# A change to a kernel

A Trainium2 kernel in raw Bass. Each change is traced through the code before it is run; then its result is given, and at the end why.

## The inputs

From the reference program:

~~~python
kernel_name = 'mk_seq_preln_d4_jaxref_r8_82fd76'
~~~

The reference program's inputs, by name, type and shape:

~~~text
L0_attn_x: float32 [2, 1024, 256]
L0_attn_Wq: float32 [256, 256]
L0_attn_bq: float32 [256]
L0_attn_Wk: float32 [256, 256]
L0_attn_bk: float32 [256]
L0_attn_Wv: float32 [256, 256]
L0_attn_bv: float32 [256]
L0_attn_Wo: float32 [256, 256]
L0_attn_bo: float32 [256]
L0_ffn_in_gamma: float32 [256]
L0_ffn_in_beta: float32 [256]
L0_ffn_agg_w: float32 [256, 256]
L0_ffn_agg_b: float32 [256]
L0_ffn_pn_gamma: float32 [256]
L0_ffn_pn_beta: float32 [256]
L0_ffn_d1_w: float32 [256, 1024]
L0_ffn_d1_b: float32 [1024]
L0_ffn_d2_w: float32 [1024, 256]
L0_ffn_d2_b: float32 [256]
L0_ffn_bc_w: float32 [256, 256]
L0_ffn_bc_b: float32 [256]
L0_ffn_gate_w: float32 [256, 256]
L0_ffn_gate_b: float32 [256]
L0_ffn_out_gamma: float32 [256]
L0_ffn_out_beta: float32 [256]
L1_attn_Wq: bfloat16 [4, 256, 256]
L1_attn_bq: bfloat16 [4, 256]
L1_attn_Wk: bfloat16 [4, 256, 256]
L1_attn_bk: bfloat16 [4, 256]
L1_attn_Wv: bfloat16 [4, 256, 256]
L1_attn_bv: bfloat16 [4, 256]
L1_attn_Wo: bfloat16 [4, 256, 256]
L1_attn_bo: bfloat16 [4, 256]
L1_ffn_w_norm: float32 [256]
L1_ffn_w_router: float32 [256, 32]
L1_ffn_w_gate: float32 [32, 256, 176]
L1_ffn_w_up: float32 [32, 256, 176]
L1_ffn_w_down: float32 [32, 176, 256]
L1_ffn_sw_gate: float32 [256, 704]
L1_ffn_sw_up: float32 [256, 704]
L1_ffn_sw_down: float32 [704, 256]
L1_ffn_w_shared_gate: float32 [256, 1]
L2_attn_ln_w: float32 [256]
L2_attn_ln_b: float32 [256]
L2_attn_in_proj_w: float32 [1288, 256]
L2_attn_dt_bias: float32 [8]
L2_attn_A_log: float32 [8]
L2_attn_Dp: float32 [8]
L2_attn_norm_w: float32 [512]
L2_attn_out_proj_w: float32 [256, 512]
L2_attn_fc1_w: float32 [1024, 256]
L2_attn_fc1_b: float32 [1024]
L2_attn_fc2_w: float32 [256, 1024]
L2_attn_fc2_b: float32 [256]
L2_ffn_gate_w: float32 [8, 256]
L2_ffn_expert_gate: float32 [8, 176, 256]
L2_ffn_expert_up: float32 [8, 176, 256]
L2_ffn_expert_down: float32 [8, 256, 176]
L2_ffn_shared_gate: float32 [352, 256]
L2_ffn_shared_up: float32 [352, 256]
L2_ffn_shared_down: float32 [256, 352]
L3_attn_w_qkvz: float32 [8192, 256]
L3_attn_w_ba: float32 [64, 256]
L3_attn_conv_w: float32 [6144, 1, 4]
L3_attn_A_log: float32 [32]
L3_attn_dt_bias: float32 [32]
L3_attn_norm_weight: float32 [64]
L3_attn_w_out: float32 [256, 2048]
L3_ffn_w_gate_up: float32 [2048, 256]
L3_ffn_w_proj: float32 [256, 1024]
~~~

## The kernel

This version passes the check below. Parts that the changes do not touch are left out, as marked.

~~~python
import numpy as np
from contextlib import ExitStack
import concourse.bass as bass
from concourse import mybir
FIRST_STAGE, LAST_STAGE = 0, 7
F32 = mybir.dt.float32
BF16 = mybir.dt.bfloat16
I32 = mybir.dt.int32
U32 = mybir.dt.uint32
ALU = mybir.AluOpType
ACT = mybir.ActivationFunctionType
AX = mybir.AxisListType
P = 128
B, S, H = 2, 1024, 256
T = B * S
NT = T // P
KC = H // P
BANK = 512
class Core:
    def __init__(self, nc, es, dram):
        self.nc, self.dram = nc, dram
        sb = lambda name, shape, dt=F32: es.enter_context(nc.sbuf_tensor(name, shape, dt))
        self.x = sb("x_resid", [P, NT, H])
        self.h = sb("h_norm", [P, NT, H])
        self.hT = sb("h_normT", [P, KC, T])
# ... lines 26 to 32 stand in the diff
    def __enter__(self):
        self.es.__enter__()
# ... lines 35 to 41 left out
    def sb(self, name, shape, dt=F32):
        return self.es.enter_context(self.nc.sbuf_tensor(f"{self.tag}_{name}", shape, dt))
    def sem(self, name):
        self.sems.append(self.nc.alloc_semaphore(f"{self.tag}_{name}"))
        return self.sems[-1]
    def block(self):
        return self.es.enter_context(self.nc.Block())
# ... lines 49 to 60 stand in the diff
            pool.memset(core.ones[:], 1.0)
            for i, v in enumerate((1e-5, 1e-6, float(np.finfo(np.float32).eps), 1.0)):
                pool.memset(core.eps[:, i:i + 1], v)
            pool.wait_ge(filled, 1)
            pool.affine_select(out=core.ident[:], in_=core.ident[:], compare_op=ALU.not_equal, fill=1.0,
                               base=0, pattern=[[-1, P]], channel_multiplier=1).then_inc(shaped, 1)
            pool.wait_ge(shaped, 1)
def store(core):
    nc = core.nc
    with Phase(core, "out") as ph:
        stored = ph.sem("stored")
        block = ph.block()
        @block.sync
        def _(sp):
            sp.dma_start(core.dram["out"], core.x[:]).then_inc(stored, 16)
            sp.wait_ge(stored, 16)
# ... lines 77 to 96 stand in the diff
            for t in range(NT):
                dve.tensor_scalar(core.h[:, t, :], core.x[:, t, :], mv[:, t, 0:1], rstd[:, t:t + 1],
                                  ALU.subtract, ALU.mult).then_inc(h_ready, 1)
        @block.scalar
        def _(act):
            act.wait_ge(mv_ready, NT)
            act.activation(std[:], mv[:, :, 1], ACT.Sqrt, bias=core.eps[:, 0:1]).then_inc(std_ready, 1)
            for u in range(NT // 2):
                act.wait_ge(turned, u + 1)
                act.activation(core.hT[:, :, u * 2 * P:(u + 1) * 2 * P],
                               core.ps[:, u % 4, :].rearrange("p (k n) -> p k n", k=KC), ACT.Copy).then_inc(copied, 1)
        @block.tensor
        def _(pe):
            for u in range(NT // 2):
                if u >= 4:
                    pe.wait_ge(copied, u - 3)
                pe.wait_ge(h_ready, 2 * u + 2)
                for k in range(KC):
                    for j in range(2):
                        c = k * 2 * P + j * P
                        last = pe.transpose(core.ps[:, u % 4, c:c + P], core.h[:, 2 * u + j, k * P:(k + 1) * P],
                                            core.ident[:])
                last.then_inc(turned, 1)
# ... lines 120 to 123 left out
NQ = S // P
def attention0(core):
    nc, ps, hT, dram = core.nc, core.ps, core.hT, core.dram
    with Phase(core, "a0") as ph:
# ... lines 128 to 140 left out
        mx = ph.sb("mx", [P, B * NQ, 2, NH0])
# ... lines 142 to 147 left out
        names = ("const", "const2", "wload0", "wload1", "wvload", "zero", "idb", "proj", "rotd", "qr", "kr", "qb", "kzd", "vproj", "vd", "smax", "mxd", "topd",
                 "filled", "freed", "sc", "pr", "pv", "ocop", "yout", "xadd")
        (const, const2, wload0, wload1, wvload, zeroed, idb, proj, rotd, q_ready, k_ready, qb_ready, kz_ready, vproj, v_done, smax, mx_ready, top_ready,
         filled, freed, scores, probs, pv_done, o_copied, y_done, x_added) = (
            ph.sem(n) for n in names)
        block = ph.block()
# ... lines 154 to 196 left out
        def _(sp):
            sp.dma_start(wqk[:, 0], dram["a0_wqk"][:, 0]).then_inc(wload0, 16)
            for dst, name in ((bqk, "a0_bqk"), (cos, "a0_cos"), (sin, "a0_sin"), (par, "a0_par")):
                sp.dma_start(dst[:], dram[name]).then_inc(const, 16)
            sp.dma_start(wqk[:, 1], dram["a0_wqk"][:, 1]).then_inc(wload1, 16)
            sp.dma_start(wv[:], dram["a0_wv"]).then_inc(wvload, 16)
            for dst, name in ((bv, "a0_bv"), (gather, "a0_gather"), (spread, "a0_spread"), (pick, "a0_pick"), (wo, "a0_wo")):
                sp.dma_start(dst[:], dram[name]).then_inc(const2, 16)
# ... lines 205 to 408 left out
        def _(dve):
# ... lines 410 to 433 left out
            def tops(u):
                b, f, qb = units[u]
                qs = slice(b * NQ + 4 * qb, b * NQ + 4 * qb + 4)
# ... lines 437 to 440 left out
            for n, (u, p, qt, part, sg) in enumerate(spans):
# ... lines 442 to 444 left out
                dve.tensor_reduce(mx[:, b * NQ + qt, part, m:m + 5:4], ps[:, 2 * (n % 3):2 * (n % 3) + 2, 0:k1 - k0], AX.X,
# ... lines 446 to 456 left out
            def held():
                nonlocal ring, fills
                fills += 1
                dve.wait_ge(filled, fills)
# ... lines 461 to 469 left out
            def visit(n):
                if n - 1 in ends:
                    turned(later[n - 1][0])
                if n < len(later):
# ... lines 474 to 476 left out
                    for j in range(2):
                        m = 2 * f + p + 4 * (2 * sg + j)
                        dve.tensor_reduce(mx[:, b * NQ + qt, part, m:m + 1], ps[:, bank(), 0:k1 - k0], AX.X, ALU.max).then_inc(freed, 1)
# ... lines 480 to 498 left out
                visit(2 * n + 1)
# ... lines 500 to 505 stand in the diff
    bqk = np.zeros((P, HF0, 4), np.float32)
# ... lines 507 to 509 left out
    for f in range(HF0):
        rows = slice(f * P, (f + 1) * P)
        for c, (w, bias) in enumerate((("Wq", "bq"), ("Wk", "bk"))):
            w, bias = a["L0_attn_" + w], a["L0_attn_" + bias]
            for s, order in enumerate((np.arange(H), swap)):
                wqk[:, f, :, 2 * c + s, :] = w[order[rows]].T.reshape(KC, P, P).transpose(1, 0, 2)
                bqk[:, f, 2 * c + s] = bias[order[rows]]
# ... lines 517 to 534 left out
class Chain:
    def __init__(self, eng, sem, base=0):
        self.eng, self.sem, self.base, self.n = eng, sem, base, 0
    def link(self, ins):
        self.n += 1
        ins.then_inc(self.sem, 1)
        self.eng.wait_ge(self.sem, self.base + self.n)
# ... lines 542 to 544 left out
def thought0(core):
    nc, ps, hT, dram = core.nc, core.ps, core.hT, core.dram
    with Phase(core, "f0") as ph:
        agg, bc, gate_w = (ph.sb(n, [P, KC, H]) for n in ("agg", "bc", "gate_w"))
# ... lines 549 to 556 left out
        mean, std, rstd = (ph.sb(n, [P, B]) for n in ("mean", "std", "rstd"))
        a1, g1 = ph.sb("a1", [P, MC0, B]), ph.sb("g1", [P, MC0, B])
        rep, bcast = ph.sb("rep", [P, KC, B, P]), ph.sb("bcast", [P, B, H])
# ... lines 560 to 568 stand in the diff
        chain = ps[:, 4, :]
        SUM, VAR, LIN = chain[:, 0:B], ps[:, 5, 0:B], ps[:, 6, 0:MC0 * B].rearrange("p (m b) -> p m b", b=B)
# ... lines 571 to 573 left out
        def _(sp):
            for dst, name in ((cols, "f0_cols"), (agg, "f0_agg"), (gate_w, "f0_gate_w")):
                sp.dma_start(dst[:], dram[name]).then_inc(load_first, 16)
            for dst, name in ((d1, "f0_d1"), (d2, "f0_d2"), (bc, "f0_bc"), (bc_b, "f0_bc_b"), (gate_b, "f0_row_gate_b"), (out_g, "f0_row_g"), (out_b, "f0_row_b")):
                src = dram[name]
                if name.startswith("f0_row"):
                    src = src.broadcast_to([P, H])
                sp.dma_start(dst[:], src).then_inc(load, 16)
        @block.tensor
        def _(pe):
            pe.wait_ge(load_first, 16 * 3)
# ... lines 585 to 628 left out
            for b in range(B):
                dst = chain[:, b * H:(b + 1) * H]
                for k in range(KC):
                    pe.matmul(dst, rep[:, k, b, :], bc[:, k, :], start=(k == 0), stop=False)
# ... lines 633 to 635 left out
        def _(act):
# ... lines 637 to 641 left out
            act.activation(std[:], VAR, ACT.Sqrt, bias=core.eps[:, 1:2], scale=1.0 / H).then_inc(std_ready, 1)
            with act.Fori(0, STEPS0) as s:
                act.wait_ge(var_sum, s + 2)
                act.activation(std[:], VAR, ACT.Sqrt, bias=core.eps[:, 1:2], scale=1.0 / H).then_inc(std_ready, 1)
# ... lines 646 to 651 left out
            for c in range(4):
                if c == 1:
                    act.wait_ge(bc_done, 1)
                    act.activation(bcast[:], chain.rearrange("p (b n) -> p b n", b=B), ACT.Copy).then_inc(bc_ready, 1)
                act.wait_ge(biased, 4 * c + 4)
                act.activation(gate[:, 4 * c:4 * c + 4, :], gate[:, 4 * c:4 * c + 4, :], ACT.Sigmoid).then_inc(sig, 1)
            for b in range(B):
                act.wait_ge(aggr, (b + 1) * HALF)
                act.activation(so[:, b * HALF:(b + 1) * HALF], mv[:, b * HALF:(b + 1) * HALF, 1], ACT.Sqrt,
                               bias=core.eps[:, 1:2]).then_inc(so_ready, 1)
        @block.vector
        def _(dve):
            dve.wait_ge(load_first, 16 * 3)
            def norm_t(own, n, v, g, b):
# ... lines 666 to 669 left out
                dve.wait_ge(std_ready, n + 1)
                own.link(dve.reciprocal(rstd[:], std[:]))
                own.link(dve.tensor_tensor(cen[:], cen[:], over(rstd[:]), ALU.mult))
                own.link(dve.tensor_tensor(cen[:], cen[:], both(g), ALU.mult))
                dve.tensor_tensor(t[:], cen[:], both(b), ALU.add).then_inc(t_ready, 1)
            own = Chain(dve, dve_own)
# ... lines 676 to 679 left out
            with dve.Fori(0, STEPS0) as s:
                own = Chain(dve, dve_own, 5 + 6 * s)
# ... lines 682 to 694 left out
            own = Chain(dve, dve_own, 5 + 6 * STEPS0)
            def rows_own(b):
                dve.wait_ge(bc_ready, 1)
                dve.wait_ge(sig, 2 * b + 2)
# ... lines 699 to 704 left out
            def moments_own(b):
                for n in range(b * HALF, (b + 1) * HALF):
                    i = n - b * HALF
                    if i < ON_POOL:
                        dve.wait_ge(o_ready, b * ON_POOL + i + 1)
                    dve.bn_stats(stats[:, n, :], o[:, n, :]).then_inc(stat, 1)
                for n in range(b * HALF, (b + 1) * HALF):
                    dve.wait_ge(stat, n + 1)
                    dve.bn_aggr(mv[:, n, :], stats[:, n, :]).then_inc(aggr, 1)
            def finish(b):
                tiles = range(b * HALF, (b + 1) * HALF)
                dve.wait_ge(aggr, (b + 1) * HALF)
                for n in tiles:
                    dve.scalar_tensor_tensor(out=o[:, n, :], in0=o[:, n, :], scalar=mv[:, n, 0:1], in1=out_g[:], op0=ALU.subtract,
                                             op1=ALU.mult).then_inc(norm, 1)
                dve.wait_ge(so_ready, b + 1)
                own.link(dve.reciprocal(ro[:, b * HALF:(b + 1) * HALF], so[:, b * HALF:(b + 1) * HALF]))
# ... lines 722 to 735 stand in the diff
            for n in range(NT):
                pool.tensor_tensor(core.x[:, n, :], core.x[:, n, :], out_b[:], ALU.add)
            for n in range(NT):
                pool.wait_ge(gated, n + 1)
                pool.tensor_tensor(gate[:, n, :], gate[:, n, :], gate_b[:], ALU.add).then_inc(biased, 1)
            pool.wait_ge(bc_ready, 1)
            own = Chain(pool, pool_own)
            for b in range(B):
                for n in range(b * HALF, b * HALF + ON_POOL):
                    pool.wait_ge(sig, n // 4 + 1)
                    own.link(pool.tensor_tensor(o[:, n, :], gate[:, n, :], bcast[:, b, :], ALU.mult))
                    pool.tensor_tensor(o[:, n, :], o[:, n, :], core.h[:, n, :], ALU.add).then_inc(o_ready, 1)
# ... lines 748 to 763 left out
def attention1(core):
    nc, ps, hT, dram = core.nc, core.ps, core.hT, core.dram
    with Phase(core, "a1") as ph:
# ... lines 767 to 773 left out
        probT = ph.sb("probT", [P, 2, NQ, BANK])
        nmax, nbias, rs, rinv = (ph.sb(n, [P, 2]) for n in ("nmax", "nbias", "rs", "rinv"))
        (load0, load, w_ready, wqk_done, wqk_ready, wvo_done, wvo_ready, vec_done, vec_ready, q_done, q_ready, v_done, v_ready, s_done,
         own_dve, nb_ready, p_ready, pn_ready, turned, pT_ready, o_done, o_ready, y_done, x_added) = (ph.sem(n) for n in (
             "load0", "load", "w", "wqk_done", "wqk", "wvo_done", "wvo", "vec_done", "vec", "q_done", "q", "v_done", "v", "s_done",
             "own_dve", "nb", "p", "pn", "turned", "pT", "o_done", "o", "y", "x_added"))
        ternary = Quantize3(core, ph)
        assert NQ3 == LAYERS1 and LAYERS1 % 2 == 0
        block = ph.block()
# ... lines 783 to 787 left out
        def _(sp):
            sp.dma_start(b16[:, 0:LAYERS1], dram["a1_b"]).then_inc(load0, 16)
            sp.dma_start(w16[:, 0], dram["a1_w"][:, 0]).then_inc(load0, 16)
            sp.dma_start(w16[:, 1:LAYERS1], dram["a1_w"][:, 1:]).then_inc(load, 16)
            ternary.transfers(sp)
        @block.tensor
        def _(pe):
# ... lines 795 to 811 left out
            def weighted(l, blk):
                b = blk * QB // NQ
                pe.wait_ge(pT_ready, 2 * NT * l + 2 * QB * (blk + 1))
                for m in range(KC):
                    if blk >= 1:
                        pe.wait_ge(o_ready, 8 * l + 2 * blk + m - 1)
# ... lines 818 to 821 left out
            def layer(l, xT):
                pe.wait_ge(wqk_ready, l + 1)
                for n, (m, tb) in enumerate(QBLOCKS):
# ... lines 825 to 830 left out
                    if m == 0 and tb == T // BANK - 1 and l > 0:
                        pe.wait_ge(o_ready, 8 * l)
# ... lines 833 to 875 left out
            pe.wait_ge(o_ready, 8 * LAYERS1)
            for u in range(NT // 2):
                if u >= 4:
                    pe.wait_ge(x_added, u - 3)
# ... lines 880 to 886 left out
        def _(act):
# ... lines 888 to 890 left out
            def output(l, s, blk):
                for m in range(KC):
                    act.wait_ge(o_done, 8 * l + 2 * blk + m + 1)
                    act.activation(flow[s][1][:, m, blk * BANK:(blk + 1) * BANK], ps[:, 6 + m, :], ACT.Identity,
                                   bias=bvo[:, s, m:m + 1]).then_inc(o_ready, 1)
# ... lines 896 to 924 left out
        def _(dve):
# ... lines 926 to 969 left out
                layer(l, l % 2)
            for u in range(NT // 2):
# ... lines 972 to 977 stand in the diff
    return {"a1_w": np.stack([np.stack([k_major(w[l]) for w in ws], 1) for l in range(LAYERS1)], 1),
            "a1_b": np.stack([np.stack([as_cols(b[l]) for b in bs], 1) for l in range(LAYERS1)], 1)}
E1, TOP1, F1, CAP1 = 32, 4, 176, 128
# ... lines 981 to 986 left out
def experts1(core):
    nc = core.nc
    with Phase(core, "m1") as outer:
        wv = outer.sb("wv", [P, TOP1, NT])
        gidx = outer.sb("gidx", [P, TOP1, NT], I32)
# ... lines 992 to 999 left out
def shared_rows(pe, core, blocks, sgu, sd, hid, gu, hid_ready, down, x_added):
    ps, hT = core.ps, core.hT
    for b, tb in enumerate(blocks):
# ... lines 1003 to 1012 left out
        for j in range(4):
            if b >= 1 and j % 2 == 0:
                pe.wait_ge(x_added, 4 * b + j - 2)
# ... lines 1016 to 1027 left out
def route1(core, rows_in, wv, gidx, sgu, sd, sgate, wgu, wd):
    nc, ps, hT, dram, x1 = core.nc, core.ps, core.hT, core.dram, core.h
    with Phase(core, "r1") as ph:
        wn, wr = ph.sb("wn", [P, H]), ph.sb("wr", [P, KC, E1 + 1])
        before, base = ph.sb("before", [P, P]), ph.sb("base", [P, E1])
        four_t, zero = ph.sb("four_t", [P, NT]), ph.sb("zero", [P, 2048])
        ss, std, rstd = ph.sb("ss", [P, NT]), ph.sb("std", [P, NT]), ph.sb("rstd", [P, NT])
        squares = hT[:].rearrange("p k n -> p (k n)")
        pad = E1 + TOP1
# ... lines 1037 to 1043 left out
        prod, got = ph.sb("prod", [P, NT, E1]), ph.sb("got", [P, TOP1, 3, NT])
        sidx = ph.sb("sidx", [P, TOP1, NT], I32)
        silu, hid = ph.sb("silu", [P, 3, BANK]), ph.sb("hid", [P, 2, SC, BANK])
        (load, zeroed, zero_put, consts, x_h, ss_ready, std_ready, x1_ready, turned, hT_ready, logit, ex_in, ex_ready,
         own_dve, mask_ready, counted, routed, scattered, gu, silu_ready, hid_ready, down, x_added, sg_ready, groups) = (
            ph.sem(n) for n in ("load", "zeroed", "zero_put", "consts", "x_h", "ss", "std", "x1", "turned", "hT", "logit", "ex_in",
                                "ex", "own_dve", "mask", "counted", "routed", "scattered", "gu", "silu", "hid", "down",
                                "x_added", "sg", "groups"))
        block = ph.block()
        NTB = T // BANK
        HALF = NT // 2
# ... lines 1055 to 1057 left out
        def _(sp):
            sp.dma_start(wn[:], dram["m1_wn"].broadcast_to([P, H])).then_inc(load, 16)
            for dst, name in ((wr, "m1_wr"), (sgu, "m1_sgu"), (sd, "m1_sd")):
                sp.dma_start(dst[:], dram[name]).then_inc(load, 16)
            sp.wait_ge(zeroed, 1)
            for i in range(4):
                sp.dma_start(rows_in.rearrange("(p r) n -> p (r n)", p=P)[:, i * 2048:(i + 1) * 2048],
                             zero[:]).then_inc(zero_put, 16)
            for g in range(2):
                sp.dma_start(wgu[:, g], dram["m1_wgu"][g].rearrange("p e k n -> p (e k n)")).then_inc(groups, 16)
                sp.dma_start(wd[:, g], dram["m1_wd"][g].rearrange("p e k n -> p (e k n)")).then_inc(groups, 16)
            sp.wait_ge(groups, 16 * 4)
# ... lines 1070 to 1209 left out
def expert_rows1(core, rows_in, rows_out, wgu, wd):
    nc, ps, dram = core.nc, core.ps, core.dram
    with Phase(core, "e1") as ph:
# ... lines 1213 to 1215 left out
        loaded = [ph.sem("loaded0"), ph.sem("loaded1")]
        y_free = [ph.sem("y_free0"), ph.sem("y_free1")]
        turned, xT_ready, gu, silu_ready, hid_ready, down, y_ready = (
            ph.sem(n) for n in ("turned", "xT", "gu", "silu", "hid", "down", "y"))
        block = ph.block()
# ... lines 1221 to 1224 left out
        def _(sp):
            def one(ap, g, dims):
                return ap[bass.ds(g, 1)].rearrange(f"o p {dims} -> (o p) {dims}")
            for s in range(2):
                sp.dma_start(xe[:, s], one(xin, s, "e n")).then_inc(loaded[s], 16)
            with sp.Fori(1, NG // 2) as i:
                for s in range(2):
                    g = 2 * i + s
                    sp.wait_ge(down, g - 1)
                    sp.dma_start(wgu[:, s], one(dram["m1_wgu"], g, "e k n")).then_inc(loaded[s], 16)
                    sp.dma_start(wd[:, s], one(dram["m1_wd"], g, "e k n")).then_inc(loaded[s], 16)
                    sp.dma_start(xe[:, s], one(xin, g, "e n")).then_inc(loaded[s], 16)
        @block.tensor
        def _(pe):
            with pe.Fori(0, NG // 2) as i:
                for s in range(2):
                    n = 2 * i + s
                    pe.wait_ge(loaded[s], 48 * i + 16)
# ... lines 1243 to 1285 left out
        def _(dve):
            with dve.Fori(0, NG // 2) as i:
                for s in range(2):
                    n = 2 * i + s
                    for b in range(2):
                        dve.wait_ge(turned, 2 * n + b + 1)
                        dve.tensor_copy(xeT[:, 2 * b:2 * b + 2].rearrange("p e k n -> p (e k n)"), ps[:, b, :]).then_inc(xT_ready, 1)
                    for e in range(EG):
                        dve.wait_ge(silu_ready, EG * n + e + 1)
                        dve.tensor_tensor(hid[:, e, :, :], ps[0:FH1, 2 + e, 2 * P:4 * P].rearrange("p (q n) -> p q n", q=2),
                                          silu[:, e, :, :], ALU.mult).then_inc(hid_ready, 1)
def combine1(core, rows_out, wv, gidx, sgu, sd, sgate):
    nc, ps = core.nc, core.ps
    RING = 8
    with Phase(core, "c1") as ph:
        row = ph.sb("row", [P, RING, H])
        silu, hid = ph.sb("silu", [P, 3, BANK]), ph.sb("hid", [P, 2, SC, BANK])
        fetched = [ph.sem(f"fetched{i}") for i in range(RING)]
        added, gu, silu_ready, hid_ready, down, x_added = (ph.sem(n) for n in ("added", "gu", "silu", "hid", "down", "x_added"))
        block = ph.block()
# ... lines 1306 to 1308 left out
        def _(pool):
            for n in range(NT * TOP1):
                t, r = n // TOP1, n % TOP1
                if n >= RING:
                    pool.wait_ge(added, n - RING + 1)
                pool.indirect_dma_start(out=row[:, n % RING, :], out_offset=None, in_=rows_out,
                                        in_offset=bass.IndirectOffsetOnAxis(ap=gidx[:, r, t:t + 1], axis=0),
                                        bounds_check=E1 * CAP1 - 1, oob_is_err=False).then_inc(fetched[n % RING], 16)
        @block.tensor
        def _(pe):
            shared_rows(pe, core, blocks, sgu, sd, hid, gu, hid_ready, down, x_added)
        @block.scalar
        def _(act):
            shared_silu(act, core, silu, gu, hid_ready, silu_ready)
        @block.vector
        def _(dve):
            def add_rows(t):
# ... lines 1326 to 1337 stand in the diff
                    dve.wait_ge(silu_ready, n + 1)
                    dve.tensor_tensor(hid[0:SM[c], b, c, :], ps[0:SM[c], 2 * (n % 3) + 1, :], silu[0:SM[c], n % 3, :],
                                      ALU.mult).then_inc(hid_ready, 1)
                    add_rows(n)
                for j in range(4):
                    t = 4 * tb + j
                    dve.wait_ge(down, 2 * b + j // 2 + 1)
                    dve.scalar_tensor_tensor(out=core.x[:, t, :], in0=ps[:, 6 + j // 2, (j % 2) * H:(j % 2 + 1) * H],
                                             scalar=sgate[:, t:t + 1], in1=core.x[:, t, :], op0=ALU.mult,
# ... lines 1347 to 1352 stand in the diff
    sd = np.zeros((P, SC, H), np.float32)
    for c, m in enumerate(SM):
# ... lines 1355 to 1369 left out
def affine_norm2(core):
    nc, ps, dram, h = core.nc, core.ps, core.dram, core.h
    with Phase(core, "n2") as ph:
        w, b = ph.sb("w", [P, H]), ph.sb("b", [P, H])
        stats, mv = ph.sb("stats", [P, NT, 6]), ph.sb("mv", [P, NT, 2])
        std, rstd = ph.sb("std", [P, NT]), ph.sb("rstd", [P, NT])
        load, stat, aggr, std_ready, own_dve, x_h, centred, scaled, h_ready, turned, copied = (
            ph.sem(n) for n in ("load", "stat", "aggr", "std", "own_dve", "x_h", "centred", "scaled", "h", "turned", "copied"))
        block = ph.block()
        @block.sync
        def _(sp):
            sp.dma_start(w[:], dram["s2_ln_w"].broadcast_to([P, H])).then_inc(load, 16)
            sp.dma_start(b[:], dram["s2_ln_b"].broadcast_to([P, H])).then_inc(load, 16)
        @block.gpsimd
        def _(pool):
            for t in range(NT):
                pool.tensor_tensor(core.x[:, t, :], core.x[:, t, :], h[:, t, :], ALU.add).then_inc(x_h, 1)
        @block.vector
        def _(dve):
            own = Chain(dve, own_dve)
            for t in range(NT):
                dve.bn_stats(stats[:, t, :], h[:, t, :]).then_inc(stat, 1)
            for t in range(NT):
                dve.wait_ge(stat, t + 1)
                dve.bn_aggr(mv[:, t, :], stats[:, t, :]).then_inc(aggr, 1)
            dve.wait_ge(std_ready, 1)
            own.link(dve.reciprocal(rstd[:], std[:]))
            dve.wait_ge(load, 32)
            for t in range(NT + 2):
                if t < NT:
                    dve.wait_ge(x_h, t + 1)
                    dve.tensor_scalar(h[:, t, :], h[:, t, :], mv[:, t, 0:1], rstd[:, t:t + 1], ALU.subtract,
# ... lines 1402 to 1409 left out
        def _(act):
            act.wait_ge(aggr, NT)
            act.activation(std[:], mv[:, :, 1], ACT.Sqrt, bias=core.eps[:, 0:1]).then_inc(std_ready, 1)
            for u in range(NT // 2):
                act.wait_ge(turned, u + 1)
                act.activation(core.hT[:, :, u * 2 * P:(u + 1) * 2 * P],
                               ps[:, u % 4, :].rearrange("p (k n) -> p k n", k=KC), ACT.Copy).then_inc(copied, 1)
        @block.tensor
        def _(pe):
            for u in range(NT // 2):
                if u >= 4:
                    pe.wait_ge(copied, u - 3)
                pe.wait_ge(h_ready, 2 * u + 2)
                for k in range(KC):
                    for j in range(2):
                        c = k * 2 * P + j * P
                        last = pe.transpose(ps[:, u % 4, c:c + P], h[:, 2 * u + j, k * P:(k + 1) * P], core.ident[:])
                last.then_inc(turned, 1)
def scan_mlp2(core):
    nc, ps, hT, dram = core.nc, core.ps, core.hT, core.dram
    with Phase(core, "c2") as ph:
# ... lines 1431 to 1439 left out
        upto, after = ph.sb("upto", [P, P]), ph.sb("after", [P, P])
# ... lines 1441 to 1449 left out
        ss, std, rstd = ph.sb("ss", [P, NT]), ph.sb("std", [P, NT]), ph.sb("rstd", [P, NT])
        hid = core.h[:].rearrange("p t n -> p (t n)").rearrange("p (a m n) -> p a m n", a=2, m=MC2)
        (load_tok, load, load_mlp, const, tokp, tok_r, dt_e, dt_r, dA_r, bcp, bc_r, gp, g_r, own_dve, seg_in, segp,
         dec_e, cbp, m_r, x_r, xp_r, intra, interp, upd, inter_r, st_r, y_r, y2_r, ss_r, sd_r, na_r,
         ring_p, evicted, out_p, x_added, biased, op_r) = (ph.sem(n) for n in (
# ... lines 1455 to 1457 left out
        block = ph.block()
        SEG, CB, RING, INTRA, INTER, UPD, OUT = 0, 1, (2, 3), 4, 5, 6, 7
        order = [b * NQ + c for c in range(NQ) for b in range(B)]
# ... lines 1461 to 1477 left out
        def _(sp):
            sp.dma_start(wtok[:], dram["s2_wtok"]).then_inc(load_tok, 16)
            sp.dma_start(dtb[:], dram["s2_dtb"].broadcast_to([P, NH2])).then_inc(load_tok, 16)
            for dst, name in ((wbc, "s2_wbc"), (wz, "s2_wz")):
                sp.dma_start(dst[:], dram[name]).then_inc(load, 16)
            for dst, name, n in ((na, "s2_alog", NH2), (dp, "s2_dp", NH2)):
                sp.dma_start(dst[:], dram[name].broadcast_to([P, n])).then_inc(load, 16)
            sp.dma_start(b2[:], dram["s2_b2"].broadcast_to([P, H])).then_inc(load_mlp, 16)
            for dst, name in ((f1, "s2_f1"), (b1, "s2_b1"), (op, "s2_op"), (nw, "s2_nw"), (f2, "s2_f2")):
                sp.dma_start(dst[:], dram[name]).then_inc(load_mlp, 16)
# ... lines 1488 to 1673 left out
        def _(act):
# ... lines 1675 to 1717 left out
            def root(n):
                act.wait_ge(ss_r, n + 1)
                act.activation(std[:, n:n + 1], ss[:, n:n + 1], ACT.Sqrt, bias=core.eps[:, 0:1], scale=1.0 / DI2).then_inc(sd_r, 1)
# ... lines 1721 to 1759 left out
        def _(dve):
            own = Chain(dve, own_dve)
            def segments(n):
                t, s = order[n], n % 2
# ... lines 1764 to 1767 left out
            def weigh(n, g):
                dve.wait_ge(dec_e, 2 * n + g + 1)
                dve.wait_ge(cbp, 2 * n + g + 1)
# ... lines 1771 to 1776 stand in the diff
                    last = dve.tensor_tensor(core.x[:, t, :], ps[:, OUT, 0:H], core.x[:, t, :], ALU.add)
                    own.link(last) if i == NT else None
                if 0 <= i - 2 < NT:
                    n, t = i - 2, order[i - 2]
                    dve.wait_ge(sd_r, n + 1)
                    own.link(dve.reciprocal(rstd[:, n:n + 1], std[:, n:n + 1]))
                    last = dve.scalar_tensor_tensor(out=core.x[:, t, :], in0=ps[:, OUT, H:2 * H], scalar=rstd[:, n:n + 1],
                                                    in1=core.x[:, t, :], op0=ALU.mult, op1=ALU.add)
                last.then_inc(x_added, 1)
# ... lines 1786 to 1815 left out
            dve.wait_ge(biased, 1)
            halves = [slice(64 * g, 64 * g + 64) for g in range(KV2)]
            for i in range(NT + 2):
                if i >= 1:
                    residuals(i)
                if i < NT:
                    n, t, s, b = i, order[i], i % 2, order[i] // NQ
# ... lines 1823 to 1849 left out
                    dve.tensor_tensor(y[:, s, :], y[:, s, :], gate[:, s, :], ALU.mult).then_inc(y2_r, 1)
                if i + 1 < NT:
# ... lines 1852 to 1857 stand in the diff
    z, x, bm, cm, dt = np.split(w, np.cumsum([DI2, P, P, DI2]))
    tokw = np.concatenate([x, bm, dt]).T
# ... lines 1860 to 1873 left out
def experts2(core):
    nc, ps, hT, dram = core.nc, core.ps, core.hT, core.dram
    NTB = T // BANK
    with Phase(core, "e2") as ph:
# ... lines 1878 to 1887 left out
        (load_r, load, const, logit, ex_in, ex_r, own_dve, w_r, turned, wT_r, gu, silu_r, wsp, hid_r, down, x_added) = (
            ph.sem(n) for n in ("load_r", "load", "const", "logit", "ex_in", "ex", "own_dve", "w", "turned", "wT", "gu", "silu", "wsp",
                                "hid", "down", "x"))
        block = ph.block()
        each = lambda v: v.unsqueeze(2).broadcast_to([P, NT, E2])
        @block.sync
        def _(sp):
            sp.dma_start(wr[:], dram["e2_wr"]).then_inc(load_r, 16)
            for dst, name in ((wgu, "e2_wgu"), (spread32, "e2_spread"), (wd, "e2_wd")):
                sp.dma_start(dst[:], dram[name]).then_inc(load, 16)
        @block.gpsimd
        def _(pool):
            pool.memset(prob[:], 2.0).then_inc(const, 1)
            pool.memset(w[:], 0.0).then_inc(const, 1)
            pool.wait_ge(const, 2)
            pool.memset(w[:, :, 0:1], 1.0).then_inc(const, 1)
            pool.wait_ge(load, 16 * 3)
            pool.tensor_copy(spread[:], spread32[:]).then_inc(const, 1)
        @block.tensor
        def _(pe):
# ... lines 1908 to 1933 left out
            for tb in range(NTB + 1):
# ... lines 1935 to 1943 left out
                if tb >= 1:
                    pe.wait_ge(hid_r, tb * RC2)
                    for j in range(4):
                        t = 4 * (tb - 1) + j
                        if t >= 2:
                            pe.wait_ge(x_added, t - 1)
# ... lines 1950 to 1971 left out
        def _(dve):
# ... lines 1973 to 2001 left out
            for tb in range(NTB + 1):
# ... lines 2003 to 2012 left out
                if tb >= 1:
                    for j in range(4):
# ... lines 2015 to 2020 stand in the diff
    up = np.concatenate([g("shared_up"), g("expert_up").reshape(-1, H)]).T
# ... lines 2022 to 2036 left out
HALF = CH3
GC3 = NC3 // 2
UNITS3 = PAIRS3 * B
# ... lines 2040 to 2056 left out
def gates3(core, ct, beta, gl, eg, egr, gcs):
    nc, ps, hT, dram = core.nc, core.ps, core.hT, core.dram
    with Phase(core, "b3") as ph:
        wba, dtb, na = ph.sb("wba", [P, KC, 4 * PAIRS3]), ph.sb("dtb", [4 * PAIRS3, 1]), ph.sb("na", [P, PAIRS3])
        z = ph.sb("z", [4 * PAIRS3, T])
        load, zp, zd, bap, beta_r, va_r, own, mag_r, ln_r, na_r, gl_r, sums, e_r = (
            ph.sem(n) for n in ("load", "zp", "zd", "bap", "beta", "va", "own", "mag", "ln", "na", "gl", "sums", "e"))
        block = ph.block()
# ... lines 2065 to 2074 left out
        def _(sp):
            sp.dma_start(ct[:], dram["d3_const"]).then_inc(load, 16)
            sp.dma_start(wba[:], dram["d3_wba"]).then_inc(load, 16)
            sp.dma_start(dtb[:], dram["d3_dtb"]).then_inc(load, 16)
            for h in range(2):
                sp.dma_start(na[64 * h:64 * h + 64], dram["d3_alog"][h:h + 1].broadcast_to([64, PAIRS3])).then_inc(load, 16)
# ... lines 2081 to 2147 left out
def heads3(core, ct, beta, gl, eg, egr, gcs):
    nc, ps, hT, dram = core.nc, core.ps, core.hT, core.dram
    with Phase(core, "h3") as ph:
# ... lines 2151 to 2183 left out
        block = ph.block()
# ... lines 2185 to 2260 left out
        def _(pool):
# ... lines 2262 to 2312 left out
            def sided(f):
                shaped = lambda v: v.rearrange("p (i x c) -> p i x c", x=2, c=DB3)
# ... lines 2315 to 2816 left out
        def _(dve):
# ... lines 2818 to 2885 left out
            def add(t, k):
# ... lines 2887 to 2889 left out
                dve.tensor_tensor(xs, ps[:, POUT[k], :].rearrange("p (t n) -> p t n", t=2), xs, ALU.add).then_inc(xa, 1)
# ... lines 2891 to 2902 left out
            def start(f, p):
                dve.sem_inc(xa, 4)
# ... lines 2905 to 2972 left out
                if t:
                    add(t, 3)
# ... lines 2975 to 2982 stand in the diff
    w = g("w_qkvz").reshape(PAIRS3, 2, 4, DK3, H)[:, :, [1, 0, 2, 3]]
    w = w.transpose(0, 4, 2, 1, 3)
# ... lines 2985 to 3016 left out
class Quantize3:
    LINKS = 10
    def __init__(self, core, ph):
        self.core = core
# ... lines 3021 to 3024 left out
        self.loaded, self.cast, self.own, self.ready = (ph.sem(f"t3_{n}") for n in ("loaded", "cast", "own", "ready"))
        self.kept = ph.sem("t3_kept")
        core.t3_q = core.nc.dram_tensor("t3_q", [P, W3], BF16).ap()
    def transfers(self, sp):
        piece = lambda ap, i: ap[:, bass.ds(i * WQ3, WQ3)]
        source, kept = self.core.dram["t3_w"], self.core.t3_q
        sp.sem_inc(self.kept, 16)
        sp.dma_start(self.raw[:], piece(source, 0)).then_inc(self.loaded, 16)
        with sp.Fori(1, NQ3) as i:
            sp.wait_ge(self.cast, i)
            sp.dma_start(self.raw[:], piece(source, i)).then_inc(self.loaded, 16)
            sp.wait_ge(self.ready, i)
            sp.dma_start(piece(kept, i - 1), self.hi[:]).then_inc(self.kept, 16)
        sp.wait_ge(self.ready, NQ3)
        sp.dma_start(piece(kept, NQ3 - 1), self.hi[:]).then_inc(self.kept, 16)
        sp.wait_ge(self.kept, 16 * NQ3 + 16)
    def quantize(self, dve, i):
# ... lines 3042 to 3045 left out
        dve.wait_ge(self.loaded, 16 * i + 16)
# ... lines 3047 to 3068 left out
def turn3(core, wgu, wp, hp):
    nc, ps = core.nc, core.ps
    NG = NGU3 * H
    PIECES = 3
    with Phase(core, "q3") as ph:
        hi = ph.sb("hi", [P, W3], BF16)
        identb = ph.sb("identb", [P, P], BF16)
        loads = [ph.sem(f"load{i}") for i in range(PIECES)]
        idb, turned, copied, split = (ph.sem(n) for n in ("idb", "turned", "copied", "split"))
        block = ph.block()
# ... lines 3079 to 3081 left out
        def _(sp):
            for i, load in enumerate(loads):
                piece = slice(i * W3 // PIECES, (i + 1) * W3 // PIECES)
                sp.dma_start(hi[:, piece], core.t3_q[:, piece]).then_inc(load, 16)
        @block.gpsimd
        def _(pool):
            pool.tensor_copy(identb[:], core.ident[:]).then_inc(idb, 1)
        @block.vector
        def _(dve):
            c = Chain(dve, split)
            rest = core.h[:].rearrange("p t n -> p (t n)").rearrange("p (k t) -> p k t", k=KC)
            value = core.hT[:]
            for n in range(PARTS3):
                c.link(dve.tensor_copy(hp[:, n], value))
                if n < PARTS3 - 1:
                    c.link(dve.tensor_tensor(rest, value, hp[:, n], ALU.subtract))
                value = rest
        @block.tensor
        def _(pe):
            pe.wait_ge(idb, 1)
            NU = len(turns) // 4
            for u in range(NU):
                if u % (NU // PIECES) == 0:
                    pe.wait_ge(loads[u // (NU // PIECES)], 16)
                if u >= 4:
                    pe.wait_ge(copied, u - 3)
                for j in range(4):
                    kind, i, k = turns[4 * u + j]
                    o = i * H + k * P if kind == 0 else NG + i * HID3 + k * P
                    last = pe.transpose(psb[:, u % 4, j * P:(j + 1) * P], hi[:, o:o + P], identb[:])
                last.then_inc(turned, 1)
        @block.scalar
        def _(act):
            for u in range(len(turns) // 4):
                kind, i, k = turns[4 * u]
                act.wait_ge(turned, u + 1)
                if kind == 0:
                    act.activation(wgu[:, :, i * P:(i + 2) * P].rearrange("p k (i n) -> p i k n", i=2),
                                   psb[:, u % 4, 0:BANK].rearrange("p (i k n) -> p i k n", i=2, k=KC), ACT.Copy).then_inc(copied, 1)
                else:
                    act.activation(wp[:, k:k + 2, :].rearrange("p k n -> p (k n)"), psb[:, u % 4, 0:BANK],
                                   ACT.Copy).then_inc(copied, 1)
def mlp3(core, wgu, wp, hp):
    nc, ps = core.nc, core.ps
    NTB = T // BANK
    with Phase(core, "g3") as ph:
        silu, hid, sq = ph.sb("silu", [P, 3, BANK]), ph.sb("hid", [P, 2, MC3, BANK]), ph.sb("sq", [P, 2, MC3, BANK])
        total = ph.sb("total", [P, 2, BANK])
        std, rinv = ph.sb("std", [P, NT]), ph.sb("rinv", [P, NT])
        gu, silu_r, hid_r, sq_r, added, ssum, std_r, rinv_r, out_p, x_added = (
            ph.sem(n) for n in ("gu", "silu", "hid", "sq", "added", "ssum", "std", "rinv", "out", "x"))
        block = ph.block()
# ... lines 3134 to 3165 left out
        def _(pool):
            for tb in range(NTB):
                for m in range(1, MC3):
                    pool.wait_ge(sq_r, tb * MC3 + m + 1)
                    if m == 1 and tb >= 2:
                        pool.wait_ge(ssum, tb - 1)
                    if m > 1:
                        pool.wait_ge(added, tb * (MC3 - 1) + m - 1)
                    pool.tensor_tensor(total[:, tb % 2, :], total[:, tb % 2, :] if m > 1 else sq[:, tb % 2, 0, :], sq[:, tb % 2, m, :],
                                       ALU.add).then_inc(added, 1)
# ... lines 3176 to 3227 left out
        core = Core(nc, es, dram)
# ... lines 3229 to 3245 left out
    dram, sent = {}, {}
    for name, v in arrays.items():
        sent[f"in_{name}"] = np.ascontiguousarray(v)
        dram[name] = nc.dram_tensor(f"in_{name}", v.shape, _mybir.dt.from_np(v.dtype), kind="ExternalInput").ap()
# ... lines 3250 to 3253 left out
~~~

## The check

Each version is built for the chip and then run in the instruction-level simulator with its race detector on. The run must end, and the outputs must be finite and agree with the reference within bounds. A version can fail by a data race, a semaphore race, a deadlock, NaN or inf, wrong values, a read of memory that it has not written, or a refusal by the build. The simulator fills memory that was never written with NaN and refuses most reads of bytes that still belong to an earlier tile.

## Change 1, to the kernel above

~~~diff
--- before.py
+++ after.py
@@ -26,7 +26,10 @@
         self.ident = sb("ident", [P, P])
         self.ones = sb("ones", [P, P])
         self.eps = sb("eps", [P, 4])
+        self.stats = sb("x_stats", [P, NT, 6])
         self.ps = es.enter_context(nc.psum_tensor("ps", [P, 8, BANK], F32))
+def measure(core, dve, t):
+    return dve.bn_stats(core.stats[:, t, :], core.x[:, t, :])
 class Phase:
     def __init__(self, core, tag):
         self.core, self.nc, self.tag, self.es, self.sems = core, core.nc, tag, ExitStack(), []
@@ -49,12 +52,22 @@
 def load_and_constants(core):
     nc = core.nc
     with Phase(core, "init") as ph:
-        loaded, filled, shaped = ph.sem("loaded"), ph.sem("filled"), ph.sem("shaped")
+        filled, shaped = ph.sem("filled"), ph.sem("shaped")
+        PIECES = 4
+        loaded = [ph.sem(f"loaded{i}") for i in range(PIECES)]
         block = ph.block()
+        piece = lambda i: range(i * NT // PIECES, (i + 1) * NT // PIECES)
         @block.sync
         def _(sp):
-            sp.dma_start(core.x[:], core.dram["x"]).then_inc(loaded, 16)
-            sp.wait_ge(loaded, 16)
+            for i in range(PIECES):
+                t0, t1 = piece(i).start, piece(i).stop
+                sp.dma_start(core.x[:, t0:t1, :], core.dram["x"][:, t0:t1, :]).then_inc(loaded[i], 16)
+        @block.vector
+        def _(dve):
+            for i in range(PIECES):
+                dve.wait_ge(loaded[i], 16)
+                for t in piece(i):
+                    measure(core, dve, t)
         @block.gpsimd
         def _(pool):
             pool.memset(core.ident[:], 0.0).then_inc(filled, 1)
@@ -77,20 +90,16 @@
 def layer_norm(core, tag):
     nc = core.nc
     with Phase(core, tag) as ph:
-        stats = ph.sb("stats", [P, NT, 6])
         mv = ph.sb("mean_var", [P, NT, 2])
         std = ph.sb("std", [P, NT])
         rstd = ph.sb("rstd", [P, NT])
-        stats_ready, mv_ready, std_ready, rstd_ready = (ph.sem(n) for n in ("stats", "mv", "std", "rstd"))
+        mv_ready, std_ready, rstd_ready = (ph.sem(n) for n in ("mv", "std", "rstd"))
         h_ready, turned, copied = ph.sem("h"), ph.sem("turned"), ph.sem("copied")
         block = ph.block()
         @block.vector
         def _(dve):
             for t in range(NT):
-                dve.bn_stats(stats[:, t, :], core.x[:, t, :]).then_inc(stats_ready, 1)
-            for t in range(NT):
-                dve.wait_ge(stats_ready, t + 1)
-                dve.bn_aggr(mv[:, t, :], stats[:, t, :]).then_inc(mv_ready, 1)
+                dve.bn_aggr(mv[:, t, :], core.stats[:, t, :]).then_inc(mv_ready, 1)
             dve.wait_ge(std_ready, 1)
             dve.reciprocal(rstd[:], std[:]).then_inc(rstd_ready, 1)
             dve.wait_ge(rstd_ready, 1)
@@ -500,6 +509,11 @@
             for t in range(NT):
                 dve.wait_ge(y_done, t + 1)
                 dve.tensor_tensor(core.x[:, t, :], ps[:, t % 8, 0:H], core.x[:, t, :], ALU.add).then_inc(x_added, 1)
+                if t >= 1:
+                    dve.wait_ge(x_added, t)
+                    measure(core, dve, t - 1)
+            dve.wait_ge(x_added, NT)
+            measure(core, dve, NT - 1)
 def layout_attention0(a):
     swap = np.arange(H).reshape(-1, 2)[:, ::-1].reshape(-1)
     wqk = np.zeros((P, HF0, KC, 4, P), np.float32)
@@ -560,9 +574,9 @@
         o, stats, mv = ph.sb("o", [P, NT, H]), ph.sb("stats", [P, NT, 6]), ph.sb("mv", [P, NT, 2])
         so, ro = ph.sb("so", [P, NT]), ph.sb("ro", [P, NT])
         (load, g_done, gated, summed, squared, var_sum, std_ready, t_ready, lin, a_ready, gelu, dlin, rep_ready, bc_done,
-         bc_ready, dve_own, pool_own, o_ready, stat, aggr, so_ready, norm, load_first, sig, biased) = (ph.sem(n) for n in (
+         bc_ready, dve_own, pool_own, o_ready, stat, aggr, so_ready, norm, load_first, sig, biased, x_done) = (ph.sem(n) for n in (
              "load", "g_done", "gated", "summed", "squared", "var_sum", "std", "t", "lin", "a", "gelu", "dlin", "rep", "bc_done",
-             "bc", "dve", "pool", "o", "stat", "aggr", "so", "norm", "load_first", "sig", "biased"))
+             "bc", "dve", "pool", "o", "stat", "aggr", "so", "norm", "load_first", "sig", "biased", "x_done"))
         block = ph.block()
         HALF = NT // B
         ON_POOL = 5
@@ -722,14 +736,20 @@
                 for n in tiles:
                     dve.wait_ge(norm, n + 1)
                     dve.scalar_tensor_tensor(out=core.x[:, n, :], in0=o[:, n, :], scalar=ro[:, n:n + 1], in1=core.x[:, n, :],
-                                             op0=ALU.mult, op1=ALU.add)
+                                             op0=ALU.mult, op1=ALU.add).then_inc(x_done, 1)
             dve.wait_ge(load, 16 * 7)
             rows_own(0)
             moments_own(0)
             rows_own(1)
             finish(0)
             moments_own(1)
+            for n in range(HALF):
+                dve.wait_ge(x_done, n + 1)
+                measure(core, dve, n)
             finish(1)
+            for n in range(HALF, NT):
+                dve.wait_ge(x_done, n + 1)
+                measure(core, dve, n)
         @block.gpsimd
         def _(pool):
             pool.wait_ge(load, 16 * 7)
@@ -972,6 +992,13 @@
                 dve.wait_ge(y_done, u + 1)
                 xs = core.x[:, 2 * u:2 * u + 2, :]
                 dve.tensor_tensor(xs, ps[:, u % 4, :].rearrange("p (t n) -> p t n", t=2), xs, ALU.add).then_inc(x_added, 1)
+                if u >= 1:
+                    dve.wait_ge(x_added, u)
+                    measure(core, dve, 2 * u - 2)
+                    measure(core, dve, 2 * u - 1)
+            dve.wait_ge(x_added, NT // 2)
+            measure(core, dve, NT - 2)
+            measure(core, dve, NT - 1)
 def layout_attention1(a):
     ws = [a["L1_attn_W" + n].transpose(0, 2, 1) for n in "qkv"] + [a["L1_attn_Wo"]]
     bs = [a["L1_attn_" + n] for n in ("bq", "bk", "bv", "bo")]
@@ -1326,12 +1353,14 @@
                 for r in range(TOP1):
                     n = t * TOP1 + r
                     dve.wait_ge(fetched[n % RING], 16 * (n // RING + 1))
-                    if r >= 1:
+                    if n >= 1:
                         dve.wait_ge(added, n)
-                    elif t >= NT // 2:
+                    if r == 0 and t >= NT // 2:
                         dve.wait_ge(x_added, t - NT // 2 + 1)
                     dve.scalar_tensor_tensor(out=core.x[:, t, :], in0=row[:, n % RING, :], scalar=wv[:, r, t:t + 1],
                                              in1=core.x[:, t, :], op0=ALU.mult, op1=ALU.add).then_inc(added, 1)
+                    if r == 0 and t >= 1:
+                        measure(core, dve, t - 1)
             for b, tb in enumerate(blocks):
                 for c in range(SC):
                     n = b * SC + c
@@ -1347,6 +1376,8 @@
                                              op1=ALU.add).then_inc(x_added, 1)
             for t in range(len(blocks) * SC, NT):
                 add_rows(t)
+            dve.wait_ge(added, NT * TOP1)
+            measure(core, dve, NT - 1)
 def layout_experts1(a):
     g = lambda n: a["L1_ffn_" + n]
     gate, up = (g(n).reshape(E1 // EG, EG, KC, P, F1).transpose(0, 3, 1, 2, 4) for n in ("w_gate", "w_up"))
@@ -1771,6 +1802,9 @@
                 d = dec[:, n % 2, grp(n, g), :].rearrange("p h t -> p (h t)")
                 dve.tensor_tensor(d, d, ps[:, CB, :], ALU.mult).then_inc(m_r, 1)
             def residuals(i):
+                if i >= 3:
+                    dve.wait_ge(x_added, i - 1)
+                    measure(core, dve, order[i - 3])
                 dve.wait_ge(out_p, i)
                 if 0 <= i - 1 < NT:
                     t = order[i - 1]
@@ -1852,6 +1886,9 @@
                     weigh(i + 1, 1)
                 if i + 2 < NT:
                     segments(i + 2)
+            dve.wait_ge(x_added, NT + 1)
+            measure(core, dve, order[NT - 2])
+            measure(core, dve, order[NT - 1])
 def layout_mixer2(a):
     g = lambda n: a["L2_attn_" + n]
     w = g("in_proj_w")
@@ -2015,6 +2052,11 @@
                         t = 4 * (tb - 1) + j
                         dve.wait_ge(down, t + 1)
                         dve.tensor_tensor(core.x[:, t, :], ps[:, 6 + t % 2, 0:H], core.x[:, t, :], ALU.add).then_inc(x_added, 1)
+                        if t >= 1:
+                            dve.wait_ge(x_added, t)
+                            measure(core, dve, t - 1)
+            dve.wait_ge(x_added, NT)
+            measure(core, dve, NT - 1)
 def layout_experts2(a):
     g = lambda n: a["L2_ffn_" + n]
     gate = np.concatenate([g("shared_gate"), g("expert_gate").reshape(-1, H)]).T
@@ -2975,8 +3017,18 @@
             def end(t):
                 for g in range(2):
                     gate(t, g)
+                dve.wait_ge(xa, 4 * UNITS3)
                 for k in range(4):
                     add(t, k)
+                    for j in range(2):
+                        measure(core, dve, 2 * k + j)
+                    if k >= 1:
+                        dve.wait_ge(xa, 4 * UNITS3 + k)
+                        for j in range(2):
+                            measure(core, dve, NQ + 2 * k - 2 + j)
+                dve.wait_ge(xa, 4 * UNITS3 + 4)
+                for j in range(2):
+                    measure(core, dve, NT - 2 + j)
             run(start, step, end)
 def layout_attention3(a):
     g = lambda n: a["L3_attn_" + n]
~~~

### Trace

1. Hunks in order.
- Core: adds `core.stats` [P, NT, 6] F32 (384 B per partition) and `measure`, a `bn_stats` of one x tile.
- init: x arrives in 4 DMAs on `loaded[0..3]`; DVE waits on each and measures.
- layer_norm: the local stats, the `stats` semaphore and the bn_stats loop go; `bn_aggr` reads `core.stats`.
- attention0: measures behind `x_added`.
- thought0: new semaphore `x_done`; measures after each half.
- attention1: measures in pairs behind `x_added`.
- combine1: the waits on `added` and `x_added` are regrouped; measures t-1.
- scan_mlp2: measures `order[i - 3]`, plus two at the end.
- experts2: measures t-1.
- heads3 `end`: waits on `xa`, measures 16 tiles.

2. Init. `piece(0)` is 0..3, `piece(3)` is 12..15. Each DMA has its own semaphore and reaches 16 once. The Trainium skill's page on DMA says only the full 16 means that all data landed, and advises one semaphore per in-flight slot; both are followed here. SP lost its `wait_ge(loaded, 16)`. Does anything still cover the load before the block ends? DVE waits for 16 on all four and then reads every tile, so the load has ended before DVE reaches the end. Source and destination slices have the same three dimensions. `core.x` is otherwise untouched there; Pool writes ident, ones and eps.

3. layer_norm. Removed waits: `stats_ready >= t + 1` before each `bn_aggr`. The writer of `core.stats` is now DVE in an earlier Phase. Is a bn_stats without an increment complete before the next phase reads it? Same-engine program order is not enough: the skill's VectorE page measures stale reads when consecutive operations have no wait. Here a Phase boundary stands between. Its body is in lines 35-41, left out. The printed passing code puts a final `scalar_tensor_tensor` into `core.x` in thought0 with no increment, and a later phase reads x on other engines, so the boundary is what carries completion. The `mv_ready` count is still NT, which ACT awaits.

4. attention0. t=0: add, x_added=1. t=1: add, then wait 1, measure 0. t=7: wait 7, measure 6. t=15: wait 15, measure 14; after the loop wait 16, measure 15. The add for tile t-1 brought the count to t, so each read follows its write. The wait comes after an already issued increment, so it cannot block for ever. attention1: u=1 waits 1 and measures 0,1; u=4 waits 4, measures 6,7; u=7 waits 7, measures 12,13; the tail waits 8, measures 14,15. All 16 are covered.

5. thought0. finish(0) gives x_done 1..8. After `moments_own(1)`, n=0..7 wait 1..8 and measure. finish(1) brings 9..16; n=8 waits 9, n=15 waits 16. Can Pool's `out_b` add still write x afterwards? Pool issues all 16 adds before its gate work. The DVE add itself reads and writes the same x tile, so it already needs those Pool adds; the new measure sits behind that same write. The two lists of semaphore names each gain one, in last place in both. Local `stats` is still declared and separate from `core.stats`.

6. combine1. n=0: no wait. n=1 waits added 1. t=1, r=0: n=4, wait added 4, add to tile 1, measure tile 0, whose four adds are n=0..3. Complete. t=8, r=0: n=32, wait added 32, and now also x_added 1; the old `elif` became a separate `if`, so r=0 keeps its wait. Measure 7. t=15: n=60, measure 14; the tail waits 64, measures 15. Does a shared add to a tile come after its measure? In combine, tile t >= 8 gets its shared add before `add_rows(t)`, forced by the x_added wait, and its measure comes in `add_rows(t + 1)`. That wait indexes tile 8 as the first shared add, so tiles 0..7 get theirs in another phase. Extra waits on `added` look back only at earlier DVE operations; Pool's ring wait on `added` is unchanged.

7. scan_mlp2. `residuals(i)` increments x_added once. i=1 makes it 1 (first add to order[0]); i=2 makes it 2 and finishes order[0]. i=3: wait 2, measure order[0]. i=10: wait 9, measure order[7], finished by i=9. i=17 (`range(NT + 2)` ends there): wait 16, measure order[14]. Then the tail waits 17, measures order[14] again, and order[15]. Is the repeat harmful? Both read the finished tile and write the same 24 bytes per partition. Between them the i=17 reciprocal goes through `own.link` and the wait for x_added 17 is met by a later DVE operation. VectorE's queue is strict FIFO, and the page on DRAIN says the next operation starts only after the pipe empties, so the rewrite cannot overlap. The value is equal either way.

8. experts2. t runs 0..15 over tb=1..4; t=1 waits 1 and measures 0, t=15 waits 15 and measures 14; the tail waits 16 and measures 15. Same count as attention0. PE's `x_added` waits are only delayed by short operations.

9. heads3. Could `wait_ge(xa, 4 * UNITS3)` exceed what was posted? `start` posts 4, each unit posts four adds, and the last unit's four are in `end`: 4 + 4(UNITS3-1) = 4·UNITS3 beforehand. The wait is just met. Each add covers 2 tiles, four make NQ=8, one batch. With the last unit on batch 1, tiles 0..7 are final. k=1: wait 4·UNITS3+1, measure 8,9. k=3: wait +3, measure 12,13; tail +4, measure 14,15. The x slice and the loop's unit order are in left-out lines, so this rests on the printed counts.

10. Stale statistics elsewhere? affine_norm2 changes x after its layer_norm, but scan_mlp2 remeasures every tile. route1's x writes precede combine1's measures. core.stats costs 384 B in each phase; the total cannot be formed.

11. No fault follows from the printed lines. The riskiest access is the heads3 read of tiles 8..15, closed by `dve.wait_ge(xa, 4 * UNITS3 + k)` and the tail's `dve.wait_ge(xa, 4 * UNITS3 + 4)`, with the hidden count as the remaining doubt. The forecast is that the version passes.

Verdict before the run: it passes the check (chance of passing: 86 in 100).

### Result

The version passed the check. It also gave the right result on a Trainium2 chip.

## Why change 1 passed

A near version failed with a data race:

~~~text
RaceCondition: Single-core race (core 0)
READ(x_resid) without proper synchronization with prior op WRITE(x_resid) which is DVE instruction #4161, but this READ is only synchronized with DVE instructions through #4158.
Prior Instruction I-48020 : DVE TensorTensor wait:S[h3_yp]>=126 out=[dt.float32@x_resid_set+2560:[[4096, 128], [1, 512]]] in=[dt.float32@ps_set+1536:[[4096, 128], [1, 512]], dt.float32@x_resid_set+2560:[[4096, 128], [1, 512]]] op=AluOpType.add  update:S[h3_xa]++1
Current Instruction I-48031 : DVE BNStats wait:S[h3_xa]>=126 out=[dt.float32@x_stats_set+60:[[96, 128], [1, 6]]] in=[dt.float32@x_resid_set+2560:[[4096, 128], [1, 256]]] 
~~~

From that version to this one (the hunks that bear on the fault; 10 others are left out):

~~~diff
--- before.py
+++ after.py
@@ -3018,15 +3018,16 @@
                 for g in range(2):
                     gate(t, g)
+                dve.wait_ge(xa, 4 * UNITS3)
                 for k in range(4):
                     add(t, k)
                     for j in range(2):
-                        core.measure(dve, 2 * k + j)
+                        measure(core, dve, 2 * k + j)
                     if k >= 1:
-                        dve.wait_ge(xa, 4 * UNITS3 - 4 + k)
+                        dve.wait_ge(xa, 4 * UNITS3 + k)
                         for j in range(2):
-                            core.measure(dve, NQ + 2 * k - 2 + j)
-                dve.wait_ge(xa, 4 * UNITS3)
+                            measure(core, dve, NQ + 2 * k - 2 + j)
+                dve.wait_ge(xa, 4 * UNITS3 + 4)
                 for j in range(2):
-                    core.measure(dve, NT - 2 + j)
+                    measure(core, dve, NT - 2 + j)
             run(start, step, end)
 def layout_attention3(a):
~~~

The easiest place to break was `end` in heads3, because `start` runs `dve.sem_inc(xa, 4)` before any unit adds. The count stands at 4 + 4(UNITS3 - 1) = 4·UNITS3 when `end` begins, and its own four adds raise it to 4·UNITS3 + 4. The version waits for exactly those values.

The near version waited for `4 * UNITS3 - 4 + k`, without the offset of 4. Its message shows `S[h3_xa]>=126` at stats offset 60, which is tile 60 / 6 = 10, so k = 2 and UNITS3 = 32. x offset 2560 is tile 2560 / 256 = 10. The prior add writes 512 elements, tiles 10 and 11, and is the k = 1 add, which brings `xa` to 130. The threshold 126 could be met by increments issued before `end`, without the k = 1 add; this version waits for 130. Its `dve.wait_ge(xa, 4 * UNITS3)` likewise orders the earlier units' adds before tiles 0 to 7 are measured.

The deciding rule, that a VectorE read of what VectorE itself wrote needs a wait that covers the write or an explicit drain, comes from the message and from the VectorE page, which says DRAIN does not make a same-engine read-after-write safe. Why tiles 8 and 9 were not named first is not printed; likely an earlier wait covered add k = 0.

The trace in hindsight. The forecast was right. Step 9 decided it: 4 + 4(UNITS3 - 1) is 128 with the message's UNITS3 = 32, and the k = 1 add makes 130, the value awaited before tile 10. No count in it is false. Step 3 rested on the left-out Phase body, step 9 on the left-out unit order and x slice, and step 10 guessed a layer_norm before affine_norm2 and unseen writes in route1. Step 7's conclusion from FIFO order and DRAIN, that the rewrite cannot overlap, is false as argued: the VectorE page calls DRAIN a start-to-start gap and no data-visibility fence, and says that a next operation that is not held starts earlier. What orders the two measures is the step's other line, the linked reciprocal and the wait for `x_added` 17. The pass settles these doubts for the checker; on the chip, a right result was seen, which does not prove every ordering.

To carry over. When a same-engine read is added behind an existing counting semaphore, recount every increment including a starting credit such as `dve.sem_inc(xa, 4)`, and check that the threshold can be met only once the producing instruction is complete, as its own increment shows here.
